# A change to a kernel

A Trainium2 kernel in Tile. Each change is traced through the code before it is run; then its result is given, and at the end why.

## The inputs

From the reference program:

~~~python
kernel_name = 'mk_decoder_preln_d1_seqx_r4_23ee3c'
~~~

The reference program's inputs, by name, type and shape:

~~~text
x: float32 [4, 512, 512]
ctx_512: float32 [4, 512, 128]
L0_attn_weight_qkv: float32 [3072, 512]
L0_attn_weight_proj: float32 [512, 2048]
L0_ffn_gate_w: float32 [8, 512]
L0_ffn_w1: float32 [8, 352, 512]
L0_ffn_w2: float32 [8, 352, 512]
L0_ffn_w3: float32 [8, 512, 352]
L0_ffn_sw1: float32 [704, 512]
L0_ffn_sw2: float32 [704, 512]
L0_ffn_sw3: float32 [512, 704]
~~~

## The kernel

This version passes the check below. Parts that the changes do not touch are left out, as marked.

~~~python
from contextlib import ExitStack
import concourse.bass as bass
import concourse.tile as tile
from concourse import mybir
from concourse.masks import make_causal_mask, make_identity
from concourse._compat import with_exitstack
F32 = mybir.dt.float32
BF16 = mybir.dt.bfloat16
AF = mybir.ActivationFunctionType
ALU = mybir.AluOpType
AX = mybir.AxisListType
PSUM = bass.MemoryType.PSUM
P = 128
B, S, HID = 4, 512, 512
NT = S // P
NC = HID // P
NKV, QPG, D = 4, 4, 128
XKV, XG, XD = 8, 4, 16
E, I = 8, 352
IS = 2 * I
NI = -(-IS // P)
TT = B * NT
NTILE = (2 * B * S + E * (P - 1)) // P
I32 = mybir.dt.int32
IC = [(0, 128), (128, 128), (256, 96)]
EPS = 1e-5
MASK = -3.0e38
@with_exitstack
def decoder_kernel(
# ... lines 30 to 32 left out
    cx: bass.AP,
    wqkvT: bass.AP,
    wprojT: bass.AP,
    gateT: bass.AP,
# ... lines 37 to 41 left out
    sw3T: bass.AP,
    out: bass.AP,
):
    nc = tc.nc
    const = ctx.enter_context(tc.tile_pool(name="const", bufs=1))
    xpool = ctx.enter_context(tc.tile_pool(name="xpool", bufs=1))
    small = ctx.enter_context(tc.tile_pool(name="small", bufs=4))
    ident = const.tile([P, P], F32, tag="ident", name="ident")
    make_identity(nc, ident)
    ident16 = const.tile([P, P], BF16, tag="ident16", name="ident16")
    nc.vector.tensor_copy(ident16, ident)
# ... lines 53 to 57 left out
    nc.gpsimd.memset(ones16, 1.0)
    tri16 = const.tile([P, P], BF16, tag="tri16", name="tri16")
    nc.gpsimd.affine_select(
        out=tri16,
        in_=ones16,
        compare_op=ALU.is_gt,
        fill=0.0,
        base=0,
        pattern=[[1, P]],
        channel_multiplier=-1,
    )
    column = const.tile([P, P], F32, tag="column", name="column")
    nc.gpsimd.iota(
        column,
        pattern=[[1, P]],
        base=0,
        channel_multiplier=0,
        allow_small_or_imprecise_dtypes=True,
    )
    back = const.tile([P, TT], F32, tag="back", name="back")
    nc.gpsimd.iota(
        back,
        pattern=[[1, TT]],
        base=-TT,
        channel_multiplier=0,
        allow_small_or_imprecise_dtypes=True,
    )
    rownum = const.tile([P, 1], F32, tag="rownum", name="rownum")
    nc.gpsimd.iota(
        rownum,
        pattern=[[0, 1]],
        base=0,
        channel_multiplier=1,
        allow_small_or_imprecise_dtypes=True,
    )
    mults = const.tile([P, E, TT], F32, tag="mults", name="mults")
    nc.gpsimd.iota(
        mults,
        pattern=[[0, E], [P, TT]],
        base=0,
        channel_multiplier=0,
        allow_small_or_imprecise_dtypes=True,
    )
    tileno = const.tile([P, NTILE, E], F32, tag="tileno", name="tileno")
    nc.gpsimd.iota(
        tileno,
        pattern=[[1, NTILE], [0, E]],
        base=0,
        channel_multiplier=0,
        allow_small_or_imprecise_dtypes=True,
    )
    mhalf = const.tile([P, NT], F32, tag="mhalf", name="mhalf")
    nc.gpsimd.memset(mhalf, -0.5)
    before = const.tile([P, E, E], F32, tag="before", name="before")
    nc.gpsimd.memset(before, 1.0)
    nc.gpsimd.affine_select(
        out=before,
        in_=before,
        compare_op=ALU.is_gt,
        fill=0.0,
        base=0,
        pattern=[[1, E], [-1, E]],
# ... lines 120 to 143 stand in the diff
            nc.tensor.transpose(t[:, c, :], src[:, c * P : (c + 1) * P], ident)
        copy(dst[:, :, s * P : (s + 1) * P], t)
    QSCALE = float(1.0 / D**0.5)
    OFF = [0, 128, 384, 768]
    late_pj = ctx.enter_context(ExitStack())
    pj = late_pj.enter_context(tc.tile_pool(name="proj", bufs=1, side="right"))
    with ExitStack() as ph:
        wp = ph.enter_context(tc.tile_pool(name="wattn", bufs=1))
        p2 = ph.enter_context(tc.tile_pool(name="a2", bufs=2))
        ps = ph.enter_context(tc.tile_pool(name="aps", bufs=2, space=PSUM))
        nc.sync.dma_start(xb[0], x[0].rearrange("(s p) d -> p s d", p=P))
        wqkv_v = wqkvT.rearrange("(c p) (g w) -> p c g w", p=P, g=NKV)
        wv = wp.tile([P, NC, NKV, D], F32, tag="wv", name="wv")
        for c in range(NC):
            nc.sync.dma_start(wv[:, c], wqkv_v[:, c, :, (QPG + 1) * D :])
        wqk, wpr = [], []
        for g in range(NKV):
            t = wp.tile([P, NC, (QPG + 1) * D], F32, tag=f"wqk{g}", name=f"wqk{g}")
            nc.sync.dma_start(t, wqkv_v[:, :, g, : (QPG + 1) * D])
            wqk.append(t)
            t = pj.tile([P, QPG, HID], F32, tag=f"wpr{g}", name=f"wpr{g}")
            nc.sync.dma_start(
                t,
                wprojT[g * QPG * D : (g + 1) * QPG * D].rearrange(
                    "(h p) d -> p h d", p=P
                ),
            )
            wpr.append(t)
            if g + 1 < B:
                nc.sync.dma_start(
                    xb[g + 1], x[g + 1].rearrange("(s p) d -> p s d", p=P)
                )
        def norm_and_v(b):
            xnT = p2.tile([P, NC, S], F32, tag="xnT", name=f"xnT{b}", bufs=1)
            xn = [
                p2.tile([P, HID], F32, tag="xn", name=f"xn{b}_{s}", bufs=4)
                for s in range(NT)
            ]
            layernorm(b, lambda s: xn[s])
            for s in range(NT):
                transpose_in(ps, xn[s], xnT, s, nc.scalar.copy)
            v = []
            for s in range(NT):
                pv = ps.tile([P, HID], F32, tag="mm", name=f"pv{b}_{s}")
                for c in range(NC):
                    nc.tensor.matmul(
                        pv,
                        lhsT=xnT[:, c, s * P : (s + 1) * P],
                        rhs=wv[:, c].rearrange("p g d -> p (g d)"),
                        start=c == 0,
                        stop=c == NC - 1,
                    )
                vt = p2.tile([P, NKV, D], F32, tag="v", name=f"v{b}_{s}", bufs=5)
                nc.scalar.copy(vt.rearrange("p g d -> p (g d)"), pv)
                v.append(vt)
            return xnT, v
        def project(b, g, h, xnT):
            pq = ps.tile([P, S], F32, tag="mm", name=f"pq{b}_{g}_{h}")
            for c in range(NC):
                nc.tensor.matmul(
                    pq,
                    lhsT=wqk[g][:, c, h * D : (h + 1) * D],
                    rhs=xnT[:, c, :],
                    start=c == 0,
                    stop=c == NC - 1,
                )
            if h == QPG:
                t = p2.tile([P, S], F32, tag="kT", name=f"kT{b}_{g}")
                nc.scalar.copy(t, pq)
            else:
                t = p2.tile([P, S], F32, tag="qT", name=f"qT{b}_{g}_{h}", bufs=3)
                nc.scalar.mul(t, pq, QSCALE)
            return t
        def softmax_rows(b, g, h, qT, kT):
            pr = p2.tile([P, 10 * P], F32, tag="pr", name=f"pr{b}_{g}_{h}")
            nmx = small.tile([P, NT], F32, tag="nmx", name=f"nmx{b}_{g}_{h}")
            sm = small.tile([P, NT], F32, tag="sm", name=f"sm{b}_{g}_{h}")
            for i in range(NT):
                n = (i + 1) * P
                sc = ps.tile([P, S], F32, tag="sc", name=f"sc{b}_{g}_{h}_{i}")
# ... lines 224 to 233 left out
                nc.vector.tensor_reduce(
                    nmx[:, i : i + 1], sc[:, :n], AX.X, ALU.max, negate=True
                )
                nc.scalar.activation(
                    pr[:, OFF[i] : OFF[i] + n],
                    sc[:, :n],
                    AF.Exp,
# ... lines 241 to 243 left out
            rs = small.tile([P, NT], F32, tag="rs", name=f"rs{b}_{g}_{h}")
            nc.vector.reciprocal(rs, sm)
            for i in range(NT):
                q = pr[:, OFF[i] : OFF[i] + (i + 1) * P]
                nc.vector.tensor_scalar(q, q, rs[:, i : i + 1], None, ALU.mult)
            return pr
        def attend(b, g, h, pr, v):
            prT = p2.tile([P, NT, S], F32, tag="prT", name=f"prT{b}_{g}_{h}", bufs=1)
            for i in range(NT):
                t = ps.tile([P, NC, P], F32, tag="t", name=f"tp{b}_{g}_{h}_{i}")
                for j in range(i + 1):
                    nc.tensor.transpose(
                        t[:, j, :], pr[:, OFF[i] + j * P : OFF[i] + (j + 1) * P], ident
                    )
                copy = nc.scalar.copy if i == 1 else nc.vector.tensor_copy
                copy(prT[:, : i + 1, i * P : (i + 1) * P], t[:, : i + 1, :])
            po = ps.tile([P, S], F32, tag="po", name=f"po{b}_{g}_{h}")
            for j in range(NT):
                nc.tensor.matmul(
                    po[:, j * P :],
                    lhsT=v[j][:, g, :],
                    rhs=prT[:, j, j * P :],
                    start=j == 0,
                    stop=j == NT - 1,
                )
            o = pj.tile([P, S], F32, tag="oT", name=f"oT{b}_{g}_{h}", bufs=NKV * QPG)
            nc.scalar.copy(o, po)
            return o
        def add_projection(b, g, outs):
            for s in range(NT):
                pj = ps.tile([P, HID], F32, tag="mm", name=f"pj{b}_{g}_{s}")
                for h in range(QPG):
                    nc.tensor.matmul(
                        pj,
                        lhsT=outs[h][:, s * P : (s + 1) * P],
                        rhs=wpr[g][:, h, :],
                        start=h == 0,
                        stop=h == QPG - 1,
                    )
                nc.vector.tensor_tensor(xb[b][:, s, :], pj, xb[b][:, s, :], ALU.add)
        late = None
        last_outs = []
        def finish(b, g, h, pr, v, outs):
            outs.append(attend(b, g, h, pr, v))
            if h == QPG - 1:
                if b == B - 1:
                    last_outs.append(outs)
                else:
                    add_projection(b, g, outs)
        for b in range(B):
            xnT, v = norm_and_v(b)
            for g in range(NKV):
                kT = project(b, g, QPG, xnT)
                outs = []
                for h in range(QPG):
                    qT = project(b, g, h, xnT)
                    pr = softmax_rows(b, g, h, qT, kT)
                    if late is not None:
                        finish(*late)
                    late = (b, g, h, pr, v, outs)
        finish(*late)
    fpool = ctx.enter_context(tc.tile_pool(name="ffn", bufs=1))
    dram = ctx.enter_context(tc.tile_pool(name="dram", bufs=1, space=bass.MemoryType.DRAM))
    normed = dram.tile([B * S + 1, HID], F32, tag="normed", name="normed")
    probs = fpool.tile([P, TT, E], F32, tag="probs", name="probs")
# ... lines 309 to 322 stand in the diff
        nonlocal sh, sw12, swl, sw3, hT
        sh = late_sh.enter_context(tc.tile_pool(name="shared", bufs=1, side="right"))
        sw12 = sh.tile([P, NC, 2, IS - HALF], F32, tag="sw12", name="sw12")
        swl = sh.tile([P, NC, 2, HALF], F32, tag="swl", name="swl")
# ... lines 327 to 338 stand in the diff
    def group(jobs, bank, name, operands, done):
        held = []
        for k, (lhsT, rhs) in enumerate(operands):
# ... lines 342 to 348 stand in the diff
                    done(held[0])
            jobs.append(job)
# ... lines 351 to 359 stand in the diff
        fn = fnTs[b]
        for j in range(NI - 1):
# ... lines 362 to 371 stand in the diff
                    bank,
                    f"sh{b}_{j}_{k}",
                    [
                        (sw12[:, c, k, j * P : (j + 1) * P], fn[:, c, :])
                        for c in range(NC)
                    ],
                    done,
# ... lines 379 to 389 stand in the diff
            jobs,
            bank,
            f"sh{b}_l",
            [(swl[:, c].rearrange("p k i -> p (k i)"), fn[:, c, :]) for c in range(NC)],
            both,
        )
        for s in range(NT):
            cols = slice(s * P, (s + 1) * P)
            group(
                jobs,
                bank,
                f"sy{b}_{s}",
                [(hT[j][:, cols], sw3[:, j, :]) for j in range(NI - 1)]
                + [(hT[NI - 1][HALF:, cols], sw3[HALF:, NI - 1, :])],
                add_to(b, s, True),
            )
        return jobs
    with ExitStack() as ph:
        p1 = ph.enter_context(tc.tile_pool(name="c1", bufs=1))
        p2 = ph.enter_context(tc.tile_pool(name="c2", bufs=2))
        ps = ph.enter_context(tc.tile_pool(name="cps", bufs=1, space=PSUM))
        NB = 4
        NU = B * XKV
        qTs = [p1.tile([P, S], F32, tag=f"qT{n}", name=f"cqT{n}") for n in range(NB)]
        kTs = [p1.tile([P, S], F32, tag=f"kT{n}", name=f"ckT{n}") for n in range(NB)]
        vpad = [
            p1.tile([P, NT, XKV, 32], F32, tag=f"vpad{n}", name=f"vpad{n}") for n in range(2)
# ... lines 417 to 439 stand in the diff
            return t[:, n * P : (n + 1) * P]
# ... lines 441 to 478 stand in the diff
            s, gp = divmod(step, 2)
            if step == 0:
                nmxs[n] = p2.tile([P, NT, XG], F32, tag="nmx", name=f"cnmx{n}")
            scs = [single(f"s1_{n}_{step}_{i}") for i in range(2)]
# ... lines 483 to 489 stand in the diff
                        start=True,
                        stop=True,
                    )
                )
# ... lines 494 to 513 stand in the diff
            q, k = qTs[n % NB], kTs[n % NB]
            t, gp = divmod(step, 2)
            scs = [
                ps.tile([P, S], F32, tag="s2", name=f"s2_{n}_{step}_{i}", bufs=3)
                for i in range(2)
            ]
            ws = [
                p2.tile([P, S], F32, tag="w", name=f"w{n}_{step}_{i}", bufs=10)
                for i in range(2)
            ]
# ... lines 524 to 530 stand in the diff
                        start=True,
                        stop=True,
                    )
# ... lines 534 to 545 stand in the diff
                    start=t == 0,
                    stop=t == NT - 1,
# ... lines 548 to 596 stand in the diff
                        start=c == 0,
# ... lines 598 to 636 stand in the diff
                bank,
                f"pl{s}",
                [
                    (last_outs[g][h][:, s * P : (s + 1) * P], wpr[g][:, h, :])
                    for g in range(NKV)
                    for h in range(QPG)
                ],
                add_to(B - 1, s),
            )
        def run(some, count):
            for job in some[:count]:
# ... lines 648 to 663 stand in the diff
                run(fill, len(fill))
                late_pj.close()
                open_shared()
            mm1, mm2, after = [], [], []
            if 0 <= m < NU:
                ws, exps = weights(m, mstep, mm2)
                after.append(exps)
            if n < NU:
                after.append(row_maxima(n, step, mm1))
            for j in range(2):
                for mm in (mm2, mm1):
                    if mm:
# ... lines 676 to 691 stand in the diff
                last = None
            if 0 < n <= NU and step == 0:
# ... lines 694 to 704 stand in the diff
                if mstep % 2 == 0:
                    held = ws
# ... lines 707 to 728 stand in the diff
    w1all = wall.tile([P, E, NC, I], F32, tag="w1all", name="w1all")
    w2all = wall.tile([P, E, NC, I], F32, tag="w2all", name="w2all")
    slots, gains = [], []
    with ExitStack() as ph:
        ps = ph.enter_context(tc.tile_pool(name="dps", bufs=1, space=PSUM))
        pd = ph.enter_context(ExitStack())
        p2 = pd.enter_context(tc.tile_pool(name="d2", bufs=1))
        sel = p2.tile([P, TT, E], BF16, tag="sel", name="sel")
        nc.vector.tensor_scalar(sel, ranks, 1.5, None, ALU.is_lt)
        pos = ps.tile([P, TT, E], F32, tag="pos", name="pos")
        nc.tensor.matmul(pos, lhsT=tri16, rhs=sel, start=True, stop=False)
        for d in range(1, TT):
            nc.tensor.matmul(
                pos[:, d:, :],
                lhsT=ones16,
                rhs=sel[:, : TT - d, :],
                start=False,
                stop=d == TT - 1,
            )
        tot = ps.tile([P, E], F32, tag="tot", name="tot")
        for d in range(TT):
            nc.tensor.matmul(
                tot, lhsT=ones16, rhs=sel[:, d, :], start=d == 0, stop=d == TT - 1
            )
        full = p2.tile([P, E, TT], F32, tag="full", name="full")
        nc.vector.tensor_tensor(
            full, tot.unsqueeze(2).to_broadcast([P, E, TT]), mults, ALU.is_gt
        )
        ntile = p2.tile([P, E], F32, tag="ntile", name="ntile")
        nc.vector.tensor_reduce(ntile, full, AX.X, ALU.add)
        ahead = p2.tile([P, E, E], F32, tag="ahead", name="ahead")
        nc.vector.tensor_tensor(
            ahead, before, ntile.unsqueeze(1).to_broadcast([P, E, E]), ALU.mult
        )
        first = p2.tile([P, E], F32, tag="first", name="first")
        nc.vector.tensor_reduce(first, ahead, AX.X, ALU.add)
        end = p2.tile([P, E], F32, tag="end", name="end")
        nc.vector.tensor_tensor(end, first, ntile, ALU.add)
        past = p2.tile([P, NTILE, E], F32, tag="past", name="past")
        nc.vector.tensor_tensor(
            past, tileno, end.unsqueeze(1).to_broadcast([P, NTILE, E]), ALU.is_ge
        )
        whose = p2.tile([P, NTILE], F32, tag="whose", name="whose")
        nc.vector.tensor_reduce(whose, past, AX.X, ALU.add)
        owner = fpool.tile([P, NTILE], I32, tag="owner", name="owner")
        nc.vector.tensor_scalar(owner, whose, float(E - 1), None, ALU.min)
        nc.vector.tensor_scalar(first, first, float(P), None, ALU.mult)
        slot = p2.tile([P, TT, E], F32, tag="slot", name="slot")
        nc.vector.tensor_tensor(
            slot, pos, first.unsqueeze(1).to_broadcast([P, TT, E]), ALU.add
        )
        for k in range(2):
            mine = p2.tile([P, TT, E], F32, tag="mine", name=f"mine{k}")
            nc.vector.scalar_tensor_tensor(
                mine, ranks, float(k), slot, ALU.is_equal, ALU.mult
            )
            at = p2.tile([P, TT], F32, tag="at", name=f"at{k}")
            nc.vector.tensor_reduce(at, mine, AX.X, ALU.add)
            t = fpool.tile([P, TT], I32, tag=f"slots{k}", name=f"slots{k}")
            nc.vector.tensor_copy(t, at)
            slots.append(t)
            nc.vector.scalar_tensor_tensor(
                mine, ranks, float(k), probs, ALU.is_equal, ALU.mult
            )
            t = fpool.tile([P, TT], F32, tag=f"gains{k}", name=f"gains{k}")
            nc.vector.tensor_reduce(t, mine, AX.X, ALU.add)
# ... lines 795 to 799 left out
        parts = []
        for op, value in ((ALU.bitwise_and, P - 1), (ALU.arith_shift_right, 7)):
# ... lines 802 to 805 left out
            parts.append(f)
        place, tile_ = parts
        pick = ps.tile([P, 5, NTILE], F32, tag="pick", name="pick")
        tiles = tileno[:, :, 0]
        for k in range(2):
            half = slice(k * TT, (k + 1) * TT)
# ... lines 812 to 814 left out
            nc.vector.tensor_tensor(
                in_tile,
                tiles.unsqueeze(1).to_broadcast([P, TT, NTILE]),
                tile_[:, half].unsqueeze(2).to_broadcast([P, TT, NTILE]),
                ALU.is_equal,
            )
            nc.vector.tensor_tensor(
                at_place,
                column.unsqueeze(1).to_broadcast([P, TT, P]),
                place[:, half].unsqueeze(2).to_broadcast([P, TT, P]),
                ALU.is_equal,
            )
            nc.vector.tensor_scalar(nums[:, :, 0], in_tile, rownum, None, ALU.mult)
            nc.vector.tensor_tensor(
                nums[:, :, 1],
                in_tile,
                back.unsqueeze(2).to_broadcast([P, TT, NTILE]),
                ALU.mult,
            )
            rest = gains[k]
            for i in range(3):
                g = p2.tile([P, TT], BF16, tag=f"g{i}", name=f"g{k}_{i}")
                nc.vector.tensor_copy(g, rest)
                nc.vector.tensor_tensor(
                    nums[:, :, 2 + i],
                    in_tile,
                    g.unsqueeze(2).to_broadcast([P, TT, NTILE]),
                    ALU.mult,
                )
                if i < 2:
                    left = p2.tile([P, TT], F32, tag=f"left{i}", name=f"left{k}_{i}")
                    nc.vector.tensor_tensor(left, rest, g, ALU.subtract)
# ... lines 847 to 856 left out
        nc.vector.tensor_scalar(own, pick[:, 0], float(B * S), None, ALU.add)
        picked = fpool.tile([P, NTILE], I32, tag="picked", name="picked")
        nc.vector.scalar_tensor_tensor(picked, pick[:, 1], float(P), own, ALU.mult, ALU.add)
        gain = fpool.tile([P, NTILE], F32, tag="gain", name="gain")
        nc.vector.tensor_copy(gain, pick[:, 2])
        nc.vector.tensor_tensor(gain, pick[:, 3], gain, ALU.add)
        nc.vector.tensor_tensor(gain, pick[:, 4], gain, ALU.add)
        pd.close()
        rx = ctx.enter_context(tc.tile_pool(name="rx", bufs=2))
        for e in range(E):
            nc.sync.dma_start(w1all[:, e], w1T[e].rearrange("(c p) i -> p c i", p=P))
            nc.sync.dma_start(w2all[:, e], w2T[e].rearrange("(c p) i -> p c i", p=P))
        for job in shared_jobs(
            B - 1, lambda name: ps.tile([P, S], F32, tag="fill", name=name, bufs=4)
        ):
            job()
    late_sh.close()
    rows = out.rearrange("b s d -> (b s) d")
    with ExitStack() as ph:
        wl = ph.enter_context(tc.tile_pool(name="wall3", bufs=1, side="right"))
        p2 = ph.enter_context(tc.tile_pool(name="r2", bufs=2))
        ps = ph.enter_context(tc.tile_pool(name="rps", bufs=2, space=PSUM))
        w3all = wl.tile([P, E, len(IC), HID], F32, tag="w3all", name="w3all")
        for e in range(E):
# ... lines 881 to 884 left out
        def enter(t):
            xg = rx.tile([P, HID], F32, tag="xg", name=f"xg{t}", bufs=4)
            nc.gpsimd.indirect_dma_start(
                out=xg,
                out_offset=None,
                in_=normed,
                in_offset=bass.IndirectOffsetOnAxis(ap=picked[:, t : t + 1], axis=0),
            )
            xT = rx.tile([P, NC, P], F32, tag="xT", name=f"xT{t}")
            transpose_in(ps, xg, xT, 0, nc.scalar.copy)
            loads, (e,) = nc.values_load_multi_w_load_instructions(
                owner[0:1, t : t + 1],
                engines=[mybir.EngineType.PE],
                min_val=0,
                max_val=E - 1,
                skip_runtime_bounds_check_because="a count of at most E - 1 by its minimum",
                bass_reorder=False,
            )
            for i in loads:
                tc.keep_in_program_order(i)
            h1 = ps.tile([P, I], F32, tag="h1", name=f"h1_{t}")
            h2 = ps.tile([P, I], F32, tag="h2", name=f"h2_{t}")
            for h, w in ((h1, w1all), (h2, w2all)):
                for c in range(NC):
                    nc.tensor.matmul(
                        h,
                        lhsT=xT[:, c, :],
                        rhs=w[:, e, c, :],
                        start=c == 0,
                        stop=c == NC - 1,
                    )
            sl = p2.tile([P, I], F32, tag="sl", name=f"sl{t}")
            nc.scalar.activation(sl, h1, AF.Silu)
            hm = p2.tile([P, I], F32, tag="hm", name=f"hm{t}", bufs=BEHIND + 2)
            nc.vector.tensor_tensor(hm, h2, sl, ALU.mult)
            return t, e, hm
        def leave(t, e, hm):
            ht = ps.tile([P, len(IC), P], F32, tag="ht", name=f"ht{t}", bufs=1)
            for ic, (i0, m) in enumerate(IC):
                nc.tensor.transpose(ht[:m, ic, :], hm[:, i0 : i0 + m], ident)
            hT = p2.tile([P, len(IC), P], F32, tag="hT", name=f"hT{t}")
            nc.vector.tensor_copy(hT[:, 0:2, :], ht[:, 0:2, :])
            nc.vector.tensor_copy(hT[: I - 256, 2, :], ht[: I - 256, 2, :])
            y = ps.tile([P, HID], F32, tag="y", name=f"y{t}", bufs=1)
            for ic, (_, m) in enumerate(IC):
                nc.tensor.matmul(
                    y,
                    lhsT=hT[:m, ic, :],
# ... lines 933 to 937 left out
            nc.scalar.activation(yo, y, AF.Copy, scale=gain[:, t : t + 1])
            nc.gpsimd.indirect_dma_start(
# ... lines 940 to 943 left out
                bounds_check=B * S - 1,
                oob_is_err=False,
                compute_op=ALU.add,
# ... lines 947 to 949 left out
        for t in range(NTILE):
            late.append(enter(t))
# ... lines 952 to 967 left out
):
# ... lines 969 to 971 left out
    laid = {
        "x": x,
        "cx": ctx_512,
        "wqkvT": np.swapaxes(L0_attn_weight_qkv, 0, 1),
        "wprojT": np.swapaxes(L0_attn_weight_proj, 0, 1),
        "gateT": np.swapaxes(L0_ffn_gate_w, 0, 1),
# ... lines 978 to 982 left out
        "sw3T": np.swapaxes(L0_ffn_sw3, 0, 1),
    }
    nc = bacc.Bacc("TRN2", target_bir_lowering=False, num_devices=1)
    arrays, args = {}, []
    for name, a in laid.items():
        a = np.ascontiguousarray(a)
        arrays[f"in_{name}"] = a
        args.append(
            nc.dram_tensor(
# ... lines 992 to 994 left out
    args.append(nc.dram_tensor("out_0", (B, S, HID), F32, kind="ExternalOutput").ap())
    with tile.TileContext(nc) as tc:
        decoder_kernel(tc, *args)
    r = run_bass_kernel_spmd(nc, [arrays], core_ids=[0])
    return r.results[0]["out_0"]
~~~

## The check

Each version is built for the chip and then run in the instruction-level simulator with its race detector on. The run must end, and the outputs must be finite and agree with the reference within bounds. A version can fail by a data race, a semaphore race, a deadlock, NaN or inf, wrong values, a read of memory that it has not written, or a refusal by the build. The simulator fills memory that was never written with NaN and refuses most reads of bytes that still belong to an earlier tile. Tile gives a tile its slot at its first write; tiles of one tag take their slots in the order in which the code first writes them, while other ready work may be reordered; a deadlock over slots is found when the kernel is built. The race detector takes semaphore waits and drains, with what follows from them, as order. Queue order serves between TensorE's matmuls and transposes, except in the row-tile case below; on another engine it does not order a compute instruction's write after an earlier compute instruction's read, whatever the distance. It also counts as data races, when nothing orders them, two engines on one PSUM bank and 32-partition quadrant, reads included; two matmuls from different row tiles of one tiling mode into one bank and quadrant; and two Pool instructions in which different Q7 cores both read or both write the same 16 partitions, the cores being counted from each operand's start partition. A wait on an engine's compute instruction covers its earlier compute instructions. Most reads of SBUF or PSUM bytes last written under another tensor's name are refused, padding included.

## Change 1, to the kernel above

~~~diff
--- before.py
+++ after.py
@@ -120,24 +120,29 @@
         channel_multiplier=0,
     )
     xb = [xpool.tile([P, NT, HID], F32, tag=f"x{b}", name=f"x{b}") for b in range(B)]
-    def layernorm(b, dst, engine=nc.vector):
+    def norm_parts(b, dst, vector, gpsimd, engine):
         mv = small.tile([P, NT, 2], F32, tag="mv", name=f"mv{b}")
-        for s in range(NT):
+        def moments(s):
             st = small.tile([P, 6], F32, tag="st", name=f"st{b}_{s}")
-            nc.vector.bn_stats(st, xb[b][:, s, :])
-            nc.vector.bn_aggr(mv[:, s, :], st)
-        rstd = small.tile([P, NT], F32, tag="rstd", name=f"rstd{b}")
-        nc.vector.tensor_scalar(rstd, mv[:, :, 1], EPS, None, ALU.add)
-        nc.gpsimd.tensor_tensor(rstd, rstd, mhalf, ALU.pow)
-        for s in range(NT):
-            engine.tensor_scalar(
-                dst(s),
-                xb[b][:, s, :],
-                mv[:, s, 0:1],
-                rstd[:, s : s + 1],
-                ALU.subtract,
-                ALU.mult,
-            )
+            vector.bn_stats(st, xb[b][:, s, :])
+            vector.bn_aggr(mv[:, s, :], st)
+        def apply():
+            rstd = small.tile([P, NT], F32, tag="rstd", name=f"rstd{b}")
+            vector.tensor_scalar(rstd, mv[:, :, 1], EPS, None, ALU.add)
+            gpsimd.tensor_tensor(rstd, rstd, mhalf, ALU.pow)
+            for s in range(NT):
+                engine.tensor_scalar(
+                    dst(s),
+                    xb[b][:, s, :],
+                    mv[:, s, 0:1],
+                    rstd[:, s : s + 1],
+                    ALU.subtract,
+                    ALU.mult,
+                )
+        return [lambda s=s: moments(s) for s in range(NT)] + [apply]
+    def layernorm(b, dst):
+        for part in norm_parts(b, dst, nc.vector, nc.gpsimd, nc.vector):
+            part()
     def transpose_in(ps, src, dst, s, copy):
         t = ps.tile([P, NC, P], F32, tag="t", name="t")
         for c in range(NC):
@@ -309,14 +314,19 @@
     ranks = fpool.tile([P, TT, E], F32, tag="ranks", name="ranks")
     gate = fpool.tile([P, NC, E], F32, tag="gate", name="gate")
     pinned = False
-    def matmul(*args, **kw):
-        i = nc.tensor.matmul(*args, **kw)
-        if pinned:
-            tc.keep_in_program_order(i)
-    def transpose(*args, **kw):
-        i = nc.tensor.transpose(*args, **kw)
-        if pinned:
-            tc.keep_in_program_order(i)
+    class Ordered:
+        def __init__(self, engine):
+            self.engine = engine
+        def __getattr__(self, name):
+            def call(*args, **kw):
+                i = getattr(self.engine, name)(*args, **kw)
+                if pinned:
+                    tc.keep_in_program_order(i)
+                return i
+            return call
+    tensor, vector, scalar, gpsimd, sync = (
+        Ordered(e) for e in (nc.tensor, nc.vector, nc.scalar, nc.gpsimd, nc.sync)
+    )
     HALF = P // 2
     late_sh = ctx.enter_context(ExitStack())
     def open_shared():
@@ -327,12 +337,12 @@
         sw3 = sh.tile([P, NI, HID], F32, tag="sw3", name="sw3")
         for k, w in enumerate((sw1T, sw2T)):
             w = w.rearrange("(c p) i -> p c i", p=P)
-            nc.sync.dma_start(sw12[:, :, k, :], w[:, :, : IS - HALF])
-            nc.sync.dma_start(swl[:, :, k, :], w[:, :, IS - HALF :])
-        nc.sync.dma_start(
+            sync.dma_start(sw12[:, :, k, :], w[:, :, : IS - HALF])
+            sync.dma_start(swl[:, :, k, :], w[:, :, IS - HALF :])
+        sync.dma_start(
             sw3[:, : NI - 1, :], sw3T[: IS - HALF].rearrange("(c p) d -> p c d", p=P)
         )
-        nc.sync.dma_start(sw3[HALF:, NI - 1, :], sw3T[IS - HALF :])
+        sync.dma_start(sw3[HALF:, NI - 1, :], sw3T[IS - HALF :])
         hT = [sh.tile([P, S], F32, tag=f"hT{j}", name=f"shT{j}") for j in range(NI)]
     sh = sw12 = swl = sw3 = hT = None
     fnTs = {}
@@ -342,7 +352,7 @@
             def job(k=k, lhsT=lhsT, rhs=rhs):
                 if k == 0:
                     held.append(bank(name))
-                matmul(
+                tensor.matmul(
                     held[0], lhsT=lhsT, rhs=rhs, start=k == 0, stop=k == len(operands) - 1
                 )
                 if k == len(operands) - 1:
@@ -351,9 +361,9 @@
     def add_to(b, s, store=False):
         def add(t):
             xs = xb[b][:, s, :]
-            nc.vector.tensor_tensor(xs, t, xs, ALU.add)
+            vector.tensor_tensor(xs, t, xs, ALU.add)
             if store:
-                nc.sync.dma_start(out[b, s * P : (s + 1) * P, :], xs)
+                sync.dma_start(out[b, s * P : (s + 1) * P, :], xs)
         return add
     def shared_jobs(b, bank):
         jobs = []
@@ -362,10 +372,10 @@
             sl = []
             def gate_(t, j=j, sl=sl):
                 sl.append(sh.tile([P, S], F32, tag="sl", name=f"sl{b}_{j}", bufs=2))
-                nc.scalar.activation(sl[0], t, AF.Tanh, scale=0.5)
-                nc.vector.scalar_tensor_tensor(sl[0], sl[0], 1.0, t, ALU.add, ALU.mult)
+                scalar.activation(sl[0], t, AF.Tanh, scale=0.5)
+                vector.scalar_tensor_tensor(sl[0], sl[0], 1.0, t, ALU.add, ALU.mult)
             def mul(t, j=j, sl=sl):
-                nc.vector.scalar_tensor_tensor(hT[j], t, 0.5, sl[0], ALU.mult, ALU.mult)
+                vector.scalar_tensor_tensor(hT[j], t, 0.5, sl[0], ALU.mult, ALU.mult)
             for k, done in enumerate((gate_, mul)):
                 group(
                     jobs,
@@ -379,11 +389,11 @@
                 )
         def both(t):
             sl = sh.tile([P, S], F32, tag="sl", name=f"sl{b}_l", bufs=2)
-            nc.scalar.activation(sl[:HALF], t[:HALF], AF.Tanh, scale=0.5)
-            nc.vector.scalar_tensor_tensor(
+            scalar.activation(sl[:HALF], t[:HALF], AF.Tanh, scale=0.5)
+            vector.scalar_tensor_tensor(
                 sl[HALF:], sl[:HALF], 1.0, t[:HALF], ALU.add, ALU.mult
             )
-            nc.vector.scalar_tensor_tensor(
+            vector.scalar_tensor_tensor(
                 hT[NI - 1][HALF:], t[HALF:], 0.5, sl[HALF:], ALU.mult, ALU.mult
             )
         group(
@@ -417,23 +427,23 @@
         ]
         rows0 = p1.tile([XG, S], F32, tag="rows0", name="rows0")
         rows1 = p1.tile([XG, S], F32, tag="rows1", name="rows1")
-        nc.gpsimd.memset(rows0, 0.0)
-        nc.gpsimd.memset(rows1, 1.0)
-        nc.sync.dma_start(normed[B * S : B * S + 1], rows0[0:1, :])
+        gpsimd.memset(rows0, 0.0)
+        gpsimd.memset(rows1, 1.0)
+        sync.dma_start(normed[B * S : B * S + 1], rows0[0:1, :])
         for t in qTs + kTs + vpad:
-            nc.gpsimd.memset(t, 0.0)
+            gpsimd.memset(t, 0.0)
         for t in vpad:
-            nc.gpsimd.memset(t[:, :, :, XD : XD + 1], 1.0)
+            gpsimd.memset(t[:, :, :, XD : XD + 1], 1.0)
         def heads(t):
             return t.rearrange("(h r) s -> h r s", r=32)
         for t in kTs:
-            nc.sync.dma_start(heads(t)[:, XD, :], rows1)
+            sync.dma_start(heads(t)[:, XD, :], rows1)
         ctxs = []
         for b in range(B):
             t = p1.tile([P, NT, XKV * XD], F32, tag=f"ctx{b}", name=f"ctx{b}")
-            nc.sync.dma_start(t, cx[b].rearrange("(s p) d -> p s d", p=P))
+            sync.dma_start(t, cx[b].rearrange("(s p) d -> p s d", p=P))
             ctxs.append(t)
-        nc.sync.dma_start(gate, gateT.rearrange("(c p) e -> p c e", p=P))
+        sync.dma_start(gate, gateT.rearrange("(c p) e -> p c e", p=P))
         def single(name):
             return ps.tile([P, S], F32, tag="s1", name=name, bufs=3)
         def quarter(t, n):
@@ -441,38 +451,41 @@
         xnTs, ctxTs = {}, {}
         def enter(b):
             xn = p2.tile([P, NT, HID], F32, tag="xn", name=f"cxn{b}", bufs=1)
-            layernorm(b, lambda s: xn[:, s, :], nc.vector if b == 0 else nc.gpsimd)
-            nc.gpsimd.tensor_copy(
-                vpad[b % 2][:, :, :, 0:XD],
-                ctxs[b].rearrange("p s (k d) -> p s k d", d=XD),
+            parts = norm_parts(
+                b, lambda s: xn[:, s, :], vector, gpsimd, vector if b == 0 else gpsimd
             )
             ctxT = p2.tile([P, S], F32, tag="ctxT", name=f"ctxT{b}", bufs=1)
             xnT = p2.tile([P, NC, S], F32, tag="xnT", name=f"cxnT{b}", bufs=1)
             ctxTs[b], xnTs[b] = ctxT, xnT
+            def values():
+                gpsimd.tensor_copy(
+                    vpad[b % 2][:, :, :, 0:XD],
+                    ctxs[b].rearrange("p s (k d) -> p s k d", d=XD),
+                )
             def keys():
                 t = single(f"tc{b}")
                 for s in range(NT):
-                    transpose(quarter(t, s), ctxs[b][:, s, :], ident)
-                nc.scalar.copy(ctxT, t)
+                    tensor.transpose(quarter(t, s), ctxs[b][:, s, :], ident)
+                scalar.copy(ctxT, t)
             def tokens(s):
                 t = single(f"tx{b}_{s}")
                 for c in range(NC):
-                    transpose(quarter(t, c), xn[:, s, c * P : (c + 1) * P], ident)
-                nc.scalar.copy(
+                    tensor.transpose(quarter(t, c), xn[:, s, c * P : (c + 1) * P], ident)
+                scalar.copy(
                     xnT[:, :, s * P : (s + 1) * P],
                     t.rearrange("p (c d) -> p c d", c=NC),
                 )
-            return [keys] + [lambda s=s: tokens(s) for s in range(NT)]
+            return parts + [values], [keys] + [lambda s=s: tokens(s) for s in range(NT)]
         def prepare(n):
             b, kv = divmod(n, XKV)
             q, k = heads(qTs[n % NB]), heads(kTs[n % NB])
             r = (kv % 2) * 64
-            nc.sync.dma_start(q[:, XD, :], rows0)
+            sync.dma_start(q[:, XD, :], rows0)
             for h in range(XG):
-                nc.sync.dma_start(
+                sync.dma_start(
                     q[h, 0:XD, :], xnTs[b][r + h * XD : r + (h + 1) * XD, kv // 2, :]
                 )
-                nc.sync.dma_start(k[h, 0:XD, :], ctxTs[b][kv * XD : (kv + 1) * XD, :])
+                sync.dma_start(k[h, 0:XD, :], ctxTs[b][kv * XD : (kv + 1) * XD, :])
         nmxs = {}
         def row_maxima(n, step, mm):
             q, k = qTs[n % NB], kTs[n % NB]
@@ -483,7 +496,7 @@
             for i in range(2):
                 r = 32 * (2 * gp + i)
                 mm.append(
-                    lambda i=i, r=r: matmul(
+                    lambda i=i, r=r: tensor.matmul(
                         scs[i],
                         lhsT=q[r : r + 32, s * P : (s + 1) * P],
                         rhs=k[r : r + 32, :],
@@ -494,20 +507,20 @@
             def reduce():
                 for i in range(2):
                     h = 2 * gp + i
-                    nc.vector.tensor_reduce(
+                    vector.tensor_reduce(
                         nmxs[n][:, s, h : h + 1], scs[i], AX.X, ALU.max, negate=True
                     )
             return reduce
         def shift(n):
             t = single(f"tm{n}")
-            transpose(
+            tensor.transpose(
                 t[: NT * XG, 0:P], nmxs.pop(n).rearrange("p s h -> p (s h)"), ident
             )
             m = p2.tile([NT * XG, P], F32, tag="m", name=f"cm{n}")
-            nc.vector.tensor_copy(m, t[: NT * XG, 0:P])
+            vector.tensor_copy(m, t[: NT * XG, 0:P])
             q = heads(qTs[n % NB])
             for s in range(NT):
-                nc.sync.dma_start(
+                sync.dma_start(
                     q[:, XD, s * P : (s + 1) * P], m[s * XG : (s + 1) * XG, :]
                 )
         def weights(n, step, mm):
@@ -524,7 +537,7 @@
             for i in range(2):
                 r = 32 * (2 * gp + i)
                 mm.append(
-                    lambda i=i, r=r: matmul(
+                    lambda i=i, r=r: tensor.matmul(
                         scs[i],
                         lhsT=k[r : r + 32, t * P : (t + 1) * P],
                         rhs=q[r : r + 32, :],
@@ -534,12 +547,12 @@
                 )
             def exps():
                 for i in range(2):
-                    nc.scalar.activation(ws[i], scs[i], AF.Exp, scale=1.0 / XD**0.5)
+                    scalar.activation(ws[i], scs[i], AF.Exp, scale=1.0 / XD**0.5)
             return ws, exps
         def gather(n, po, ws, t):
             b, kv = divmod(n, XKV)
             for h in range(XG):
-                matmul(
+                tensor.matmul(
                     po[32 * h : 32 * (h + 1), :],
                     lhsT=vpad[b % 2][:, t, kv, :],
                     rhs=ws[h],
@@ -548,49 +561,53 @@
                 )
         def take(n, po):
             oT = p2.tile([P, S], F32, tag="oT", name=f"coT{n}")
-            nc.scalar.copy(oT, po)
+            scalar.copy(oT, po)
             return oT
         def add_heads(n, oT):
             b, kv = divmod(n, XKV)
             t = single(f"to{n}")
             for s in range(NT):
-                transpose(quarter(t, s), oT[:, s * P : (s + 1) * P], ident)
+                tensor.transpose(quarter(t, s), oT[:, s * P : (s + 1) * P], ident)
             t = t.rearrange("p (s g d) -> p s g d", s=NT, d=32)
             rs = p2.tile([P, NT, XG], F32, tag="rs", name=f"crs{n}")
-            nc.vector.reciprocal(rs, t[:, :, :, XD])
+            vector.reciprocal(rs, t[:, :, :, XD])
             o = p2.tile([P, NT, XG, XD], F32, tag="o", name=f"co{n}")
-            nc.vector.tensor_tensor(
+            vector.tensor_tensor(
                 o,
                 t[:, :, :, 0:XD],
                 rs.unsqueeze(3).to_broadcast([P, NT, XG, XD]),
                 ALU.mult,
             )
             xs = xb[b][:, :, kv * 64 : (kv + 1) * 64]
-            nc.gpsimd.tensor_tensor(xs, xs, o.rearrange("p s g d -> p s (g d)"), ALU.add)
+            gpsimd.tensor_tensor(xs, xs, o.rearrange("p s g d -> p s (g d)"), ALU.add)
         def route(b):
             xn = p2.tile([P, NT, HID], F32, tag="xn", name=f"fxn{b}", bufs=1)
-            fnTs[b] = sh.tile([P, NC, S], F32, tag="fnT", name=f"fnT{b}")
-            layernorm(b, lambda s: xn[:, s, :], nc.vector if b == B - 1 else nc.gpsimd)
-            nc.sync.dma_start(
-                normed[b * S : (b + 1) * S].rearrange("(s p) d -> p s d", p=P), xn
+            parts = norm_parts(
+                b, lambda s: xn[:, s, :], vector, gpsimd, vector if b == B - 1 else gpsimd
             )
             def tokens(s):
+                if s == 0:
+                    fnTs[b] = sh.tile([P, NC, S], F32, tag="fnT", name=f"fnT{b}")
                 t = single(f"tf{b}_{s}")
                 for c in range(NC):
-                    transpose(quarter(t, c), xn[:, s, c * P : (c + 1) * P], ident)
-                nc.scalar.copy(
+                    tensor.transpose(quarter(t, c), xn[:, s, c * P : (c + 1) * P], ident)
+                scalar.copy(
                     fnTs[b][:, :, s * P : (s + 1) * P],
                     t.rearrange("p (c d) -> p c d", c=NC),
                 )
-            return [lambda s=s: tokens(s) for s in range(NT)]
-        def logits(b):
+                if s == NT - 1:
+                    sync.dma_start(
+                        normed[b * S : (b + 1) * S].rearrange("(s p) d -> p s d", p=P), xn
+                    )
+            return parts, [lambda s=s: tokens(s) for s in range(NT)]
+        def logits(b, then):
             held = []
             def part(s):
                 if s == 0:
                     t = bank(f"lg{b}")[:, 0 : NT * E]
                     held.append(t.rearrange("p (s e) -> p s e", e=E))
                 for c in range(NC):
-                    matmul(
+                    tensor.matmul(
                         held[0][:, s, :],
                         lhsT=fnTs[b][:, c, s * P : (s + 1) * P],
                         rhs=gate[:, c, :],
@@ -598,39 +615,44 @@
                         stop=c == NC - 1,
                     )
                 if s == NT - 1:
-                    choose(b, held[0])
+                    then(held[0])
             return [lambda s=s: part(s) for s in range(NT)]
         def choose(b, lg):
+            full = [P, NT, E, E]
             mx = small.tile([P, NT], F32, tag="gmx", name=f"gmx{b}")
-            nc.vector.tensor_reduce(mx, lg, AX.X, ALU.max)
             pb = small.tile([P, NT, E], F32, tag="pb", name=f"pb{b}")
-            nc.vector.tensor_tensor(
-                pb, lg, mx.unsqueeze(2).to_broadcast([P, NT, E]), ALU.subtract
-            )
-            nc.scalar.activation(pb, pb, AF.Exp)
-            nc.vector.tensor_reduce(mx, pb, AX.X, ALU.add)
-            nc.vector.reciprocal(mx, mx)
-            nc.vector.tensor_tensor(
-                pb, pb, mx.unsqueeze(2).to_broadcast([P, NT, E]), ALU.mult
-            )
-            full = [P, NT, E, E]
+            gt = small.tile(full, F32, tag="gt", name=f"gt{b}", bufs=1)
+            ge = small.tile(full, F32, tag="ge", name=f"ge{b}", bufs=1)
             mine = pb.unsqueeze(3).to_broadcast(full)
             theirs = pb.unsqueeze(2).to_broadcast(full)
-            gt = small.tile(full, F32, tag="gt", name=f"gt{b}", bufs=1)
-            ge = small.tile(full, F32, tag="ge", name=f"ge{b}", bufs=1)
-            nc.vector.tensor_tensor(gt, theirs, mine, ALU.is_gt)
-            nc.vector.tensor_tensor(ge, theirs, mine, ALU.is_ge)
-            nc.vector.tensor_tensor(
-                ge, ge, before.unsqueeze(1).to_broadcast(full), ALU.mult
-            )
-            nc.vector.tensor_tensor(gt, gt, ge, ALU.max)
-            mine = slice(b * NT, (b + 1) * NT)
-            nc.vector.tensor_reduce(ranks[:, mine, :], gt, AX.X, ALU.add)
-            nc.vector.tensor_copy(probs[:, mine, :], pb)
+            these = slice(b * NT, (b + 1) * NT)
+            def exp():
+                vector.tensor_reduce(mx, lg, AX.X, ALU.max)
+                vector.tensor_tensor(
+                    pb, lg, mx.unsqueeze(2).to_broadcast([P, NT, E]), ALU.subtract
+                )
+                scalar.activation(pb, pb, AF.Exp)
+            def divide():
+                vector.tensor_reduce(mx, pb, AX.X, ALU.add)
+                vector.reciprocal(mx, mx)
+                vector.tensor_tensor(
+                    pb, pb, mx.unsqueeze(2).to_broadcast([P, NT, E]), ALU.mult
+                )
+                vector.tensor_copy(probs[:, these, :], pb)
+            def compare():
+                vector.tensor_tensor(gt, theirs, mine, ALU.is_gt)
+                vector.tensor_tensor(ge, theirs, mine, ALU.is_ge)
+            def count():
+                vector.tensor_tensor(
+                    ge, ge, before.unsqueeze(1).to_broadcast(full), ALU.mult
+                )
+                vector.tensor_tensor(gt, gt, ge, ALU.max)
+                vector.tensor_reduce(ranks[:, these, :], gt, AX.X, ALU.add)
+            return [exp, divide, compare, count]
         LAG = 11
         def bank(name):
             return ps.tile([P, S], F32, tag="fill", name=name)
-        jobs, fill, po, last, oT, due = [], [], None, None, None, 0
+        jobs, fill, po, last, oT = [], [], None, None, None
         for s in range(NT):
             group(
                 fill,
@@ -648,16 +670,16 @@
                 if job is not None:
                     job()
             del some[:count]
+        moments, turn = enter(0)
+        run(moments, len(moments))
         pinned = True
-        first = enter(0)
         run(fill, 8)
-        while first:
-            run(first, 1)
+        while turn:
+            run(turn, 1)
             run(fill, 1)
         prepare(0)
         run(fill, 4)
-        entering, late_mm = [], None
-        for i in range(NU * 8 + LAG + 6):
+        for i in range(NU * 8 + LAG + 1):
             n, step = divmod(i, 8)
             m, mstep = divmod(i - LAG, 8)
             if i == 8 * XKV:
@@ -676,16 +698,14 @@
                         mm[j]()
             for f in after:
                 f()
-            if m < 0 or n >= NU:
+            if m < 0:
+                run(fill, 1)
+            elif i < 8 * XKV:
+                if mstep % 4 == 0 or len(fill) > 8 * XKV - i:
+                    run(fill, 2)
+            elif mstep % 2 == 0 or n >= NU:
                 run(fill, 2)
-            elif mstep % 2 == 0:
-                if i < 8 * XKV:
-                    run(fill, -(-2 * len(fill) // (8 * XKV - i)))
-                else:
-                    due += 9 if fill else 0
-                    run(fill, due // 4)
-                    due %= 4
-            if m >= 0 and last is not None and mstep % 2 == 1:
+            if last is not None and mstep % 2 == 1:
                 gather(*last)
                 if last[3] == NT - 1:
                     oT = (last[0], take(last[0], last[1]))
@@ -694,11 +714,14 @@
                 shift(n - 1)
             if n < NU - 1 and step == 3:
                 prepare(n + 1)
-            if n < NU and n // XKV + 1 < B:
-                if n % XKV == XKV - 3 and step == 1:
-                    entering = enter(n // XKV + 1)
-                if n % XKV == XKV - 1 or n % XKV == XKV - 2 and step >= 6:
-                    run(entering, 1)
+            b, u = divmod(n, XKV)
+            if b < B - 1:
+                if u == XKV - 4 and step == 0:
+                    moments, turn = enter(b + 1)
+                if u >= XKV - 4 and moments:
+                    run(moments, 1)
+                if u == XKV - 1 or u == XKV - 2 and step >= 6:
+                    run(turn, 1)
             if 0 <= m < NU:
                 if mstep == 0:
                     nextpo = ps.tile([P, S], F32, tag="po", name=f"cpo{m}")
@@ -707,22 +730,31 @@
                 else:
                     po = nextpo
                     last = (m, po, held + ws, mstep // 2)
-            if oT is not None and mstep == 3:
+            if oT is not None and (mstep == 3 or m == NU):
                 add_heads(*oT)
-                if oT[0] % XKV == XKV - 1:
+                if oT[0] % XKV == XKV - 1 and oT[0] < NU - 1:
                     b = oT[0] // XKV
-                    if b == B - 1:
-                        pinned = False
-                    jobs += [None] * 3 + route(b)
+                    parts, tokens = route(b)
+                    jobs += parts + [None] * 4
+                    for job in tokens:
+                        jobs += [job, None]
                     def more(b=b):
-                        fill.extend(logits(b))
-                        if b < B - 1:
-                            fill.extend(shared_jobs(b, bank))
+                        fill.extend(logits(b, lambda lg: jobs.extend(choose(b, lg))))
+                        fill.extend(shared_jobs(b, bank))
                     jobs.append(more)
                 oT = None
-            if jobs and mstep % 2 == 0:
-                run(jobs, 1)
+            run(jobs, 1)
         run(jobs, len(jobs))
+        parts, tokens = route(B - 1)
+        run(parts, len(parts))
+        run(fill, len(fill) - 16)
+        for job in tokens:
+            job()
+            run(fill, 2)
+        chosen = []
+        for job in logits(B - 1, lambda lg: chosen.extend(choose(B - 1, lg))):
+            job()
+        run(chosen, len(chosen))
         run(fill, len(fill))
         pinned = False
     wall = ctx.enter_context(tc.tile_pool(name="wall", bufs=1))
~~~

### Trace

1. The hunks in order.
- `norm_parts` splits layernorm into four `moments` and an `apply` (tags `mv`, `st`, `rstd`, `bufs=4`); `layernorm` runs them all on raw engines.
- `Ordered` wraps five engines. While `pinned`, each call goes through `tc.keep_in_program_order`. Loads, shared jobs and adds use the wrappers.
- `enter` and `route` return lists of parts and of token jobs. `values` becomes a job, `fnT` is allocated in `tokens(0)`, and the `normed` store moves to `tokens(3)`.
- `logits` takes `then`; `choose` becomes four deferred jobs.
- The pair loop has a new length, `range(NU * 8 + LAG + 1)`, new rates for `fill`, and `add_heads` at `mstep == 3 or m == NU`.
- A tail after the loop does `route(B - 1)`, the shared jobs that are left, logits and choose.

2. Names. `__getattr__` is reached only for attributes not on the instance; `self.engine` is set in `__init__`, so there is no recursion. `pinned` in `call` is the kernel's variable. `more(b=b)` binds `b` before `b, u = divmod(n, XKV)` can change it, and `lambda lg: jobs.extend(choose(b, lg))` sees that parameter. Closed.

3. PSUM tags in `cps`: `s1` has 3 slots, `s2` 3, `po` 1, and `bank` gives `fill` the pool's default `bufs=1`. That makes 8 banks. Only one `fill` tile can be live, so its accesses must not interleave in code order when TensorE is pinned.

4. Job counts. NI = 6. `shared_jobs` makes 5 × 2 × 4 = 40 jobs, then 4 for `both`, then 4 groups of 5 + 1 = 6, so 24: 68 in all. With 4 logits jobs, each batch adds 72. After the flush at i = 64 none of the earlier `pl` jobs is left.

5. Batch 0 in the loop. Unit 7's last gather is at m = 8, mstep = 1 (i = 76); `add_heads` is at i = 78. `jobs` then holds 5 parts, 4 None, 8 token entries and `more`: 18 entries. Tokens run at 87, 89, 91, 93, and `more` at 95. `fill` runs two jobs at odd i from 97 (mstep even).

6. Suspicion: does a shared matmul take the `fill` slot before deferred `exp` reads `lg0`? Logits parts run at 97 (0, 1) and 99 (2, 3). `then` extends an empty `jobs`, and `run(jobs, 1)` in the same iteration emits `exp`. The next fill job is at 101. For batch 1, `more` runs at 159 with 72 − 64 = 8 jobs left; the logits pairs fall at 169 and 171, again aligned. For batch 2, `more` at 223 finds 16 left; the logits fall at 241 and 243. The even counts close this.

7. `fnT`, one slot. Batch 0's last read is its 48th job, the 24th call, i = 143; `tokens(0)` of batch 1 is at 151. Batch 1's last read is job 8 + 48 = 56 from 161, the 28th call, i = 215. `tokens(0)` of batch 2 is also at 215, but `run(fill, 2)` stands before `run(jobs, 1)` there. Closed with no room to spare.

8. `xn`, one slot, and the c2 tags. `enter(1)` starts at i = 32, its `apply` runs at 36, and its last token at 58. `route(0)` applies at 82 and its last read is at 93; `enter(2)` applies at 100. `ctxT` and `xnT` are rewritten from 118, after `prepare(15)` at 115, and `prepare(16)` is at 123, after the last token at 122. `w` has at most 8 live of 10. Closed.

9. The loop's end. The last i is 32·8 + 11 = 267. Then i − LAG = 256, so m = 32 and mstep = 0. Unit 31's last pair sets `last` at mstep 7, i = 266. Its gather needs `if last is not None and mstep % 2 == 1:`, which first holds at i = 268, outside the range. No later line calls `gather`, `take` or `add_heads`. So `xb[3]` never gets unit 31's contribution in columns 448 to 511. This would be wrong, if the kernel is built and runs.

10. Jobs left at the end of the loop. Inserted: 3 × 72 = 216. Calls: 80 at odd i from 97 to 255, and 12 for i = 256 to 267 through `n >= NU`. That is 184 jobs done, 32 left. `run(fill, len(fill) - 16)` does 16 and leaves the last 16 of batch 2. They are all `sy` jobs, since 24 of those close the list; `fnT2`'s readers are done before `tokens(0)` of batch 3.

11. The tail with these numbers. 24 − 16 = 8 `sy` jobs are done: `sy2_0` complete, `sy2_1` two of six. Four tokens with `run(fill, 2)` do 8 more, so 16 are done: `sy2_1` complete, `sy2_2` four of six. The two matmuls with k = 4 and k = 5 of `sy2_2`, and its `add`, are still in `fill`.

12. Next comes
`for job in logits(B - 1, lambda lg: chosen.extend(choose(B - 1, lg))): job()`.
`part(0)` calls `bank("lg3")` and writes it by `tensor.matmul`. This needs the only `fill` slot, held by `sy2_2`. That tile is released after all its accessors, among them the two matmuls emitted only by the final `run(fill, len(fill))`.

13. Could the scheduler move those two matmuls ahead? They go through `tensor.matmul` with `pinned` still true; `pinned = False` stands after the final run. So each is kept behind the `lg3` matmul on TensorE. The `lg3` matmul waits for the slot, the slot waits for the `sy2_2` matmuls, and they wait behind the `lg3` matmul. The cycle does not depend on timing. Would step 9's missing iteration alter it? No: any `len(fill)` of at least 16 at that point leaves exactly 16.

14. Other places, briefly. `both` writes `sl[HALF:]` from `sl[:HALF]` as before. The `normed` store reads `xn` after `apply`, a dependency that Tile tracks. `choose` for batch 3 runs after all logits parts. No new operand breaks an engine rule: GpSimd takes only SBUF operands here, and the Trainium skill's PSUM page bars it from PSUM.

15. Ranking. The slot cycle of steps 11 to 13 is certain and is found when the kernel is built, before any value is computed. The lost gather of step 9 would matter only in a run that the build does not reach. The forecast is a deadlock over the `fill` slot.

Verdict before the run: it deadlocks (chance of passing: 3 in 100).

### Result

The version deadlocked.

~~~text
DeadlockException: Deadlock detected!
Tile lg3_10873 (needed by I-10874, InstMatmult from kernel.py::322) is waiting for a slot of tag 'fill' of pool 'cps' (bufs=1); all of that tag's slots are held by sy2_2_10861.
If the tiles on a line above must be live at the same time, raise bufs= for their tag or give some of them another tag.
  line 1028, in kernel: with tile.TileContext(nc) as tc:
~~~

## Trying a fix

Steps 11 to 13 found it: `lg3` needs the one `fill` slot while `sy2_2` has two pinned matmuls unissued. The remainder before the logits must be whole groups of six, so 14 replaces 16. Step 9's lost gather is mended by a range ending at `LAG + 2`.

~~~diff
--- before.py
+++ after.py
@@ -680,5 +680,5 @@
         prepare(0)
         run(fill, 4)
-        for i in range(NU * 8 + LAG + 1):
+        for i in range(NU * 8 + LAG + 2):
             n, step = divmod(i, 8)
             m, mstep = divmod(i - LAG, 8)
@@ -748,5 +748,5 @@
         parts, tokens = route(B - 1)
         run(parts, len(parts))
-        run(fill, len(fill) - 16)
+        run(fill, len(fill) - 14)
         for job in tokens:
             job()
~~~

The added i = 268 issues unit 31's last gather, copy and `add_heads`, and leaves 30 fill jobs. Sixteen then run, which ends `fnT2`'s reads; the tokens take 8 more, so exactly the six of `sy2_3` remain. `lg3` is read by `exp` before they start. The open risk is a second fault behind the build's refusal, such as a race under the new pinned order; none shows in the recounted slots. Chance of passing: 87 in 100.

The patched version passed the check.

The run confirms that both edits together pass; it tested neither alone, nor on a chip. The patch cures the fault: `sy2_2` is finished before `lg3` is first written. It gives up two of the eight shared matmuls left to follow `choose(3)`. "must be whole groups of six" holds only while `lg3` uses `fill`; a tile from `single` would also do. The 14 still rests on hand-counted groups, a place to tie to the group size.

## Why change 1 failed

A tag with one slot admits a new tile only after every accessor of the old one, and pinned instructions keep their program order on their engine. So no other tile of the tag may be first written by a pinned instruction while the rest of a half-issued group stands pinned behind it on the same engine. In the kernel before the change, `fill.extend(logits(b))` queued the logits in `fill` itself, behind every earlier group.

The second rule comes from step 9: where a loop gathers behind the step that makes the weights, the loop or the code after it must still gather the last pair and add the result. The earlier range, with `LAG + 6`, reached that point.

On a chip. The build stops while the instructions are being ordered, so no program exists and nothing reaches a chip.

The trace in hindsight. The forecast of a deadlock was right. Steps 10 to 13 decided it and they hold.

Step 13 took the meaning of `keep_in_program_order` from its name, since its body is not printed; the result bears it out. Step 9's lost gather of unit 31 is real by the code, but the build stopped before any values existed. The patched version ends at i = 268, where `mstep` is 1, so the gather is issued, and `m == NU` lets `add_heads` follow in the same iteration. No run had that loss alone, so its effect was never shown.

To carry over. When a tile is first written between slices of a queue of groups, count whether half-done groups hold every slot of its tag at that point. If they do, and what is left of them is pinned behind that first write on the same engine, the order closes a cycle.
